# A change to a kernel

A Trainium2 kernel in raw Bass. Each change is traced through the code before it is run; then its result is given, and at the end why.

## The inputs

From the reference program:

~~~python
kernel_name = 'mk_decoder_preln_d1_seqx_r4_d2cd27'
~~~

The reference program's inputs, by name, type and shape:

~~~text
x: float32 [16, 256, 256]
ctx_2048: float32 [16, 256, 512]
mask_BxS2_fk1: float32 [16, 256]
L0_attn_w_qkv: float32 [1024, 256]
L0_attn_w_gated: float32 [512, 256]
L0_attn_w_proj: float32 [256, 512]
L0_attn_decay: float32 [8]
L0_xattn_W_src: float32 [512, 512]
L0_xattn_b_src: float32 [512]
L0_xattn_W_tgt: float32 [256, 256]
L0_xattn_b_tgt: float32 [256]
L0_xattn_W_out: float32 [256, 512]
L0_xattn_b_out: float32 [256]
L0_ffn_rw1: float32 [256, 256]
L0_ffn_rb1: float32 [256]
L0_ffn_rw2: float32 [256, 8]
L0_ffn_rb2: float32 [8]
L0_ffn_ew1: float32 [8, 256, 512]
L0_ffn_eb1: float32 [8, 512]
L0_ffn_ew2: float32 [8, 512, 256]
L0_ffn_eb2: float32 [8, 256]
~~~

## The kernel

This version passes the check below. Parts that the changes do not touch are left out, as marked.

~~~python
import concourse.bass as bass
from concourse import mybir
from contextlib import ExitStack
B, T, D, CTX = 16, 256, 256, 512
P = 128
NT = B * T // P
TPB = T // P
KD, KC = D // P, CTX // P
NH = 8
DV = 512 // NH
DH = D // NH
HPG = P // DH
KV = 512 // P
E, H = 8, 512
KH = H // P
SC = T + P
# ... lines 17 to 23 stand in the diff
X_ITEMS = (["act", "dve", "act", "dve"] + ["act"] * 5 + ["act", "dve"] * 2 + ["act"] * 4 + ["act", "dve"] * 2
           + ["act", "act", "dve", "dve", "dve"])
(X_V, X_Y, X_T2, X_Q, X_S, X_P, X_RS, X_U, X_RB, X_O, X_NK) = (
# ... lines 27 to 29 left out
R_BANKS, X_BANKS, Z_BANKS = 3, 4, 1
TOPK = 2
# ... lines 32 to 37 stand in the diff
SCALE = DH ** -0.5
def previous(items, n, ring):
# ... lines 40 to 44 left out
def build(nc, x, ctxT, maskrow, maskcol, wqkT, wvT, wgT, wpT, decay, wsT, bsk, bsv, wtT, bt, woT, bo,
# ... lines 46 to 54 left out
    with ctx:
        def sb(name, shape, dt=f32, stack=None):
            return (stack or ctx).enter_context(nc.sbuf_tensor(name, shape, dt))
        def sem(name):
            return ctx.enter_context(nc.semaphore(name))
        psum = ctx.enter_context(nc.psum_tensor("psum", [P, 8, BANK], f32))
        run = sb("run", [P, E])
        base = sb("base", [P, E])
        pad = sb("pad", [P, ROW])
        iota_t = sb("iota_t", [P, FT])
        parity = sb("parity", [P, FT])
# ... lines 66 to 76 left out
        t_pad = sb("t_pad", [P, FT])
        tab_f = sb("tab_f", [P, FT])
        before_t = sb("before_t", [P, FT])
# ... lines 80 to 86 stand in the diff
        ident = sb("ident", [P, P])
# ... lines 88 to 96 stand in the diff
        rot_a = s1("rot_a", [P, TPB, 2 * D])
        rot_b = s1("rot_b", [P, TPB, 2 * D])
        vc = s1("vc", [P, TPB, 512])
        gate = s1("gate", [P, KV, T])
# ... lines 101 to 142 stand in the diff
        ones1 = s1("ones1", [2, P])
        ones1b = s1("ones1b", [P, P], bf16)
        iota8 = s1("iota8", [P, E])
        xc = s1("xc", [P, TPB, D])
        before = s1("before", [P, P], bf16)
        onesb = s1("onesb", [P, P], bf16)
        xn3 = s1("xn3", [P, TPB, ROW])
        ids = s1("ids", [P, NT])
# ... lines 151 to 155 left out
        mhalf = s1("mhalf", [P, TPB * NH])
        before_f = R[:, 5, 0:P]
# ... lines 158 to 163 stand in the diff
        rsum = s1("rsum", [P, TPB, NH])
        rinv = s1("rinv", [P, TPB, NH])
# ... lines 166 to 175 left out
        wt = s1("wt", [P, TPB, TOPK])
# ... lines 177 to 183 left out
        two = ctx
# ... lines 185 to 190 stand in the diff
        hT = s2("hT", [P, 2, 2, KH * P], f32r)
        yo = s2("yo", [P, 4, D])
        w_part = s2("w_part", [P, 2, TOPK])
# ... lines 194 to 200 stand in the diff
        r_by_dve = sem("r_by_dve")
# ... lines 202 to 209 left out
        wvc_done = sem("wvc_done")
        setup = sem("setup")
        ones_s = sem("ones_s")
        setup2 = sem("setup2")
        neg_done = sem("neg_done")
        rotab = sem("rotab")
        rot = sem("rot")
# ... lines 217 to 222 stand in the diff
        r1_s = sem("r1_s")
# ... lines 224 to 229 left out
        phase1 = sem("phase1")
# ... lines 231 to 263 left out
        picked = sem("picked")
# ... lines 265 to 271 stand in the diff
        mrow_in = sem("mrow_in")
# ... lines 273 to 308 left out
        def hold(eng):
            eng.sem_inc(held, 1)
        def rbank(n):
            return psum[:, n % R_BANKS, :]
        def xbank(n):
            return psum[:, R_BANKS + n % X_BANKS, :]
# ... lines 315 to 320 stand in the diff
            xv = x.rearrange("(n p) d -> p n d", p=P)
            outv = out.rearrange("(n p) d -> p n d", p=P)
            def load(name, dst, src):
                sp.dma_start(dst, src).then_inc(ld[name], 16)
# ... lines 325 to 347 stand in the diff
            def store_x2(b):
                sp.wait_ge(xc_s, b + 1)
                sp.dma_start(outv[:, tiles(b), :], xc[:]).then_inc(x2_out, 16)
# ... lines 351 to 363 stand in the diff
                context(b)
                sp.wait_ge(xa_used, b + 1)
                load_x(b + 1)
                store_x2(b - 1)
            sp.wait_ge(x_filled, x_item(B - 2, X_V[1]))
# ... lines 369 to 371 left out
            def weights(e):
                for n, src in enumerate((ew1, ew2)):
                    sp.dma_start(w12[:, e, n, 1, :].bitcast(f32), src[:, e, :]).then_inc(w_in[e], 16)
            sp.wait_ge(*r_read(B - 1, R_RB + 1))
            for e in range(EARLY):
                weights(e)
            sp.wait_ge(*x_read(B - 1, X_O))
# ... lines 379 to 385 stand in the diff
                at = sp.value_load(run_i[0:1, e:e + 1], min_val=e * CAP, max_val=e * CAP + B * T)
                sp.dma_start(slot_in[bass.ds(at, P), :], pad[:]).then_inc(padded, 16)
            sp.dma_start(slot_in[E * CAP:ROWS, :], pad[:]).then_inc(padded, 16)
            sp.wait_ge(tab_s, 4)
            sp.wait_ge(padded, 16 * (E + 1))
# ... lines 391 to 401 left out
            with sp.Fori(2, FT // 2) as h:
                for slot in range(2):
# ... lines 404 to 406 left out
                    sp.wait_ge(picked, i - 1)
                    hold(sp)
                    load_tile(i, slot)
        @block.tensor
# ... lines 411 to 416 stand in the diff
                        last = nc.tensor.transpose(bank[:, c * T + t * P:c * T + (t + 1) * P],
                                                   src[:, t, c * P:(c + 1) * P], ident[:])
                return last
            def filled(ring, ins):
                ins.then_inc({"r": r_filled, "x": x_filled, "z": z_filled}[ring], 1)
            def r_xt(b):
                pe.wait_ge(xn_s[0], b * TPB + TPB)
                pe.wait_ge(*r_free(b, R_XT))
                filled("r", transpose_rows(rbank(R_XT), xn, KD))
            def r_qk(b):
# ... lines 427 to 448 stand in the diff
                pe.wait_ge(rot, TPB * (b + 1))
                for n in range(2):
                    pe.wait_ge(*r_free(b, R_QT + n))
                    filled("r", transpose_rows(rbank(R_QT + n), rot_a[:, :, n * D:(n + 1) * D], KD))
            def r_scores(b, h):
                if h == 0:
                    pe.wait_ge(*r_read(b, R_KT))
                pe.wait_ge(*r_free(b, R_S[h]))
                g, r = h // HPG, DH * (h % HPG)
                o = rbank(R_S[h])
                mm(o[:, 0:T], kT[r:r + DH, g, 0:P], qT[r:r + DH, g, :], True, True)
                filled("r", mm(o[:, T:SC], kT[r:r + DH, g, P:T], qT[r:r + DH, g, P:T], True, True))
            def r_out(b):
# ... lines 462 to 472 left out
            def r_var(b):
                pe.wait_ge(sq_done, 2 * (b + 1))
                pe.wait_ge(*r_free(b, R_VAR))
                for t in range(TPB):
                    for g in range(KV):
                        last = mm(rbank(R_VAR)[:, t * NH:(t + 1) * NH], sq[:, g, t * P:(t + 1) * P], sel64[:, g, :],
# ... lines 479 to 488 stand in the diff
                for n in range(2):
                    pe.wait_ge(*r_free(b, R_RB + n))
                    for j in range(2):
                        last = mm(rbank(R_RB + n)[:, j * T:(j + 1) * T], sel8[:, 2 * n + j, :], gr[:], True, True)
                    filled("r", last)
# ... lines 494 to 501 left out
            def x_t2(b):
                pe.wait_ge(xn_s[1], TPB * (b + 1))
# ... lines 504 to 522 stand in the diff
                for g in range(KD):
# ... lines 524 to 540 left out
            def x_probs(b, t, r):
# ... lines 542 to 544 left out
                for s in range(TPB):
                    for g in range(KD):
                        last = nc.tensor.transpose(xbank(n)[:, (s * KD + g) * P:(s * KD + g + 1) * P],
# ... lines 548 to 557 stand in the diff
                pe.wait_ge(*x_free(b, X_U))
                for h in range(NH):
# ... lines 560 to 570 left out
            def x_out(b):
                pe.wait_ge(*x_read(b, X_RB))
                pe.wait_ge(*x_free(b, X_O))
                for t in range(TPB):
                    o = xbank(X_O)[:, t * D:(t + 1) * D]
# ... lines 576 to 582 stand in the diff
                pe.wait_ge(*z_free(b, Z_T3))
                filled("z", transpose_rows(zbank, xn3, KD))
# ... lines 585 to 610 left out
            def turn(i, r, x, z):
# ... lines 612 to 655 left out
                if x: x_out(j)
# ... lines 657 to 678 stand in the diff
                for k in range(KD):
# ... lines 680 to 722 left out
            pe.sem_inc(xT_f, 2)
            pe.sem_inc(l1_f, 2)
# ... lines 725 to 731 stand in the diff
            step(1, 0, 1, out=False)
# ... lines 733 to 744 left out
        def _(dve):
# ... lines 746 to 754 left out
            def norm_rows(b, n, rows, dst):
                dve.wait_ge(rstd_s[n], b + 1)
                for t in range(TPB):
                    V.tensor_scalar(dst[:, t, :], rows[:, t, :], mv[:, n, t, 0:1], rstd[:, n, t:t + 1],
                                    ALU.subtract, ALU.mult).then_inc(xn_s[n], 1)
            def r_norm1a(b):
                dve.wait_ge(xa_in, 16 * (b + 1))
                norm_stats(b, 0, xa)
            def r_norm1b(b):
# ... lines 764 to 769 stand in the diff
                    p = rbank(R_QK + t)
                    V.tensor_tensor(rot_a[:, t, :], p, rc[:, t, :], ALU.mult).then_inc(rotab, 1)
# ... lines 772 to 777 left out
            def r_gate(b, n):
                dve.wait_ge(th_g, 2 * b + n + 1)
                V.scalar_tensor_tensor(gate[:, 2 * n:2 * n + 2, :].rearrange("p a s -> p (a s)"),
                                       gate[:, 2 * n:2 * n + 2, :].rearrange("p a s -> p (a s)"), 1.0,
                                       rbank(R_G[n]), ALU.add, ALU.mult).then_inc(r_by_dve, 1)
            def r_decay(b, heads):
                for h in heads:
                    dve.wait_ge(r_filled, r_item(b, R_S[h]))
                    V.tensor_tensor(R[:, h, :], rbank(R_S[h])[:, 0:SC], DM[:, h, :], ALU.mult
                                    ).then_inc(r_by_dve, 1)
            def r_z(b):
                for n in range(2):
                    dve.wait_ge(sq_done, 2 * b + n + 1)
                    V.tensor_tensor(gate[:, 2 * n:2 * n + 2, :].rearrange("p a s -> p (a s)"), rbank(R_O + n),
                                    gate[:, 2 * n:2 * n + 2, :].rearrange("p a s -> p (a s)"), ALU.mult
                                    ).then_inc(r_by_dve, 1)
            def r_var(b):
                dve.wait_ge(r_filled, r_item(b, R_VAR))
                V.tensor_scalar(gvt[:].rearrange("p t h -> p (t h)"), rbank(R_VAR)[:, 0:TPB * NH], EPS, 4.0,
                                ALU.add, ALU.mult).then_inc(r_by_dve, 1)
            def r_y(b):
                dve.wait_ge(*r_read(b, R_O + 1))
                for n in range(2):
                    dve.wait_ge(r_filled, r_item(b, R_RB + n))
                    V.tensor_tensor(yT[:, 2 * n:2 * n + 2, :].rearrange("p a s -> p (a s)"), rbank(R_RB + n),
                                    gate[:, 2 * n:2 * n + 2, :].rearrange("p a s -> p (a s)"), ALU.mult
                                    ).then_inc(r_by_dve, 1)
# ... lines 805 to 813 left out
            def x_k(b):
                dve.wait_ge(x_filled, x_item(b - 1, X_NK))
                dve.wait_ge(mrow_in, 16 * (b + 1))
                V.tensor_scalar(neg[:], mrow[:], 0.0, NEG, ALU.is_equal, ALU.mult).then_inc(neg_done, 1)
                for g in range(KD):
                    ins = V.scalar_tensor_tensor(k2T[:, g, :], xbank(X_NK)[:, g * T:(g + 1) * T], b_k[:, g:g + 1],
                                                 mrow[:], ALU.add, ALU.mult)
                ins.then_inc(x_by_dve, 1)
            def x_q(b):
                dve.wait_ge(x_filled, x_item(b, X_Q))
                for g in range(KD):
                    ins = V.scalar_tensor_tensor(q2T[:, g, :], xbank(X_Q)[:, g * T:(g + 1) * T], b_q[:, g:g + 1],
# ... lines 826 to 836 left out
            def x_probs(b, t, r):
                n = X_P[t] + r
                dve.wait_ge(x_filled, x_item(b, n))
                V.tensor_copy(pT[:, :, r::HPG, t * P:(t + 1) * P],
                              xbank(n).rearrange("p (s g t) -> p s g t", s=TPB, g=KD)).then_inc(x_by_dve, 1)
# ... lines 842 to 848 stand in the diff
                V.tensor_tensor(uT[:].rearrange("p g t -> p (g t)"), xbank(X_RB),
                                u_raw[:].rearrange("p g t -> p (g t)"), ALU.mult).then_inc(x_by_dve, 1)
            def x_x2(b):
                dve.wait_ge(x_filled, x_item(b, X_O))
# ... lines 853 to 915 left out
            def turn(i, r, x, z):
                j, k = i - 1, i - 2
# ... lines 918 to 923 stand in the diff
                if x: x_q(j)
                if r: r_gate(i, 0)
# ... lines 926 to 955 left out
            dve.sem_inc(x_by_dve, x_all_["dve"] - 1)
            dve.sem_inc(z_by_dve, z_all["dve"])
            V.memset(mhalf[:], -0.5)
            V.memset(ones1[:], 1.0).then_inc(ones_s, 1)
            dve.wait_ge(ones_s, 1)
# ... lines 961 to 966 stand in the diff
            dve.wait_ge(vmean_s, 1)
# ... lines 968 to 998 stand in the diff
            for e in range(4):
# ... lines 1000 to 1092 left out
        def _(act):
            A = nc.scalar
            def copy(dst, src, ring, name=None):
                A.activation(dst, src, ACT.Copy).then_inc({"r": r_by_act, "x": x_by_act, "z": z_by_act}[ring], 1)
            def flat(a):
# ... lines 1098 to 1104 stand in the diff
            def r_g(b, n):
                act.wait_ge(r_filled, r_item(b, R_G[n]))
                A.activation(flat(gate[:, 2 * n:2 * n + 2, :]), rbank(R_G[n]), ACT.Tanh, scale=0.5).then_inc(th_g, 1)
            def r_qkt(b):
                act.wait_ge(r_filled, r_item(b, R_QT))
                copy(flat(qT[:]), rbank(R_QT), "r")
                act.wait_ge(r_filled, r_item(b, R_KT))
                copy(flat(kT[:]), rbank(R_KT), "r")
            def r_sq(b):
                for n in range(2):
                    act.wait_ge(r_filled, r_item(b, R_O + n))
                    A.activation(flat(sq[:, 2 * n:2 * n + 2, :]), rbank(R_O + n), ACT.Square
# ... lines 1117 to 1123 stand in the diff
            def x_v(b, t):
                act.wait_ge(x_filled, x_item(b, X_V[t]))
                A.activation(v2[:, t, :], xbank(X_V[t])[:, 0:D], ACT.Copy, scale=mcol[:, bass.ds(b * TPB + t, 1)]
                             ).then_inc(x_by_act, 1)
            def x_exp(b, t, r):
# ... lines 1129 to 1132 left out
                for g in range(KD):
                    h = g * HPG + r
                    ins = A.activation(pr[:, h, :], xbank(n)[:, g * T:(g + 1) * T], ACT.Exp,
                                       bias=nmx[:, t, h:h + 1], scale=SCALE, accum_out=rsum[:, t, h:h + 1])
                ins.then_inc(x_by_act, 1)
            def x_probs(b, t, r):
                n = X_P[t] + r
                act.wait_ge(x_filled, x_item(b, n))
                for s in range(TPB):
                    ins = A.activation(pT[:, s, r::HPG, t * P:(t + 1) * P],
                                       xbank(n)[:, s * 2 * P:(s + 1) * 2 * P].rearrange("p (g t) -> p g t", g=KD),
                                       ACT.Copy)
# ... lines 1145 to 1151 stand in the diff
                act.wait_ge(z_filled, z_item(b, Z_T3))
                copy(flat(t3T[:]), zbank, "z")
            def z_r1(b):
                act.wait_ge(z_filled, z_item(b, Z_R1))
                for g in range(KD):
                    A.activation(r1th[:, g, :], zbank[:, g * T:(g + 1) * T], ACT.Tanh, bias=b_r1h[:, g:g + 1],
                                 scale=0.5)
                    ins = A.activation(r1[:, g, :], zbank[:, g * T:(g + 1) * T], ACT.Identity,
                                       bias=b_r1[:, g:g + 1])
# ... lines 1161 to 1164 left out
            def turn(i, r, x, z):
# ... lines 1166 to 1193 left out
            def high_weights(e):
                act.wait_ge(w_in[e], 2 * 16)
                for n in range(2):
                    A.activation(w12[:, e, n, 0, :], w12[:, e, n, 1, :].bitcast(f32), ACT.Copy).then_inc(hi_w, 1)
# ... lines 1198 to 1206 stand in the diff
            turn(B, False, True, True)
# ... lines 1208 to 1264 left out
        def _(pool):
            G = nc.gpsimd
            def root(b, n):
# ... lines 1268 to 1271 left out
                G.tensor_tensor(rstd[:, n, :], veps[:, n, :], mhalf[:, 0:TPB], ALU.pow).then_inc(rstd_s[n], 1)
            def rotate(b):
                for t in range(TPB):
                    pool.wait_ge(*r_read(b, R_QK + t))
                    G.tensor_tensor(rot_a[:, t, :], rot_a[:, t, :], rot_b[:, t, :], ALU.add).then_inc(rot, 1)
# ... lines 1277 to 1289 stand in the diff
                for t in range(TPB):
# ... lines 1291 to 1293 left out
            def turn(i, r, x, z):
                if r: root(i, 0)
                if x: root(i - 1, 1)
# ... lines 1297 to 1306 stand in the diff
            turn(B, False, True, True)
            turn(B + 1, False, False, True)
            pool.drain().then_inc(phase1, 1)
            def add_tile(i, half, k):
# ... lines 1311 to 1319 left out
                if not isinstance(i, int) or i > 1:
                    pool.wait_ge(added[1 - slot], others)
                    hold(pool)
                elif i == 1:
# ... lines 1324 to 1329 stand in the diff
                add_tile(k, k // 2, k)
            with pool.Fori(1, FT // 4) as turn:
# ... lines 1332 to 1336 left out
def shape_constants():
# ... lines 1338 to 1342 left out
    half = D // 2
# ... lines 1344 to 1352 left out
    rot_c = np.concatenate(cs, 1).reshape(TPB, P, 2 * D).transpose(1, 0, 2)
    rot_s = np.concatenate(sn, 1).reshape(TPB, P, 2 * D).transpose(1, 0, 2)
    delta = (np.arange(P)[:, None] == np.arange(T)).astype(f) * f(DH ** -0.5)
    v = np.arange(512).reshape(KV, P)
    head = v // DV
    sel64 = (head[:, :, None] == np.arange(NH)).astype(f).transpose(1, 0, 2) / f(DV)
    sel8 = (head[None] == np.arange(NH)[:, None, None]).astype(f)
# ... lines 1360 to 1366 stand in the diff
            "parity_in": np.tile(np.arange(FT) % 2, (P, 1)).astype(f),
            "ids_in": np.arange(B * T, dtype=f).reshape(NT, P).T,
            "base_in": np.tile(np.arange(E, dtype=f) * f(CAP), (P, 1))}
def kernel(**inputs):
# ... lines 1371 to 1375 left out
    def chunks(w):
        return w.reshape(w.shape[0] // P, P, w.shape[1]).transpose(1, 0, 2)
# ... lines 1378 to 1380 left out
    wsrc, bsrc = a["L0_xattn_W_src"], a["L0_xattn_b_src"]
    mask = a["mask_BxS2_fk1"]
    arrays = {
        "x": a["x"].reshape(B * T, D),
        "ctxT": a["ctx_2048"].reshape(B, T, KC, P).transpose(0, 3, 2, 1).reshape(B, P, KC * T),
        "maskrow": mask, "maskcol": mask.reshape(NT, P).T,
# ... lines 1387 to 1395 stand in the diff
        "ew2": a["L0_ffn_ew2"].reshape(E, KH, P, D).transpose(2, 0, 1, 3).reshape(P, E, KH * D), "eb2": a["L0_ffn_eb2"].reshape(P, E * D // P),
# ... lines 1397 to 1408 left out
~~~

## The check

Each version is built for the chip and then run in the instruction-level simulator with its race detector on. The run must end, and the outputs must be finite and agree with the reference within bounds. A version can fail by a data race, a semaphore race, a deadlock, NaN or inf, wrong values, a read of memory that it has not written, or a refusal by the build. The simulator fills memory that was never written with NaN and refuses most reads of bytes that still belong to an earlier tile. The race detector takes semaphore waits and drains, with what follows from them, as order. Queue order serves between TensorE's matmuls and transposes, except in the row-tile case below; on another engine it does not order a compute instruction's write after an earlier compute instruction's read, whatever the distance. It also counts as data races, when nothing orders them, two engines on one PSUM bank and 32-partition quadrant, reads included; two matmuls from different row tiles of one tiling mode into one bank and quadrant; and two Pool instructions in which different Q7 cores both read or both write the same 16 partitions, the cores being counted from each operand's start partition. A wait on an engine's compute instruction covers its earlier compute instructions. Most reads of SBUF or PSUM bytes last written under another tensor's name are refused, padding included.

## Change 1, to the kernel above

~~~diff
--- before.py
+++ after.py
@@ -17,7 +17,7 @@
 EPS = 1e-5
 BANK = 512
 NEG = -1e30
-R_ITEMS = (["act"] + ["dve"] * 3 + ["act"] * 3 + ["dve"] * 5 + ["act"] + ["dve"] * 4 + ["dve"] * 3 + ["act"]
+R_ITEMS = (["dve"] * 4 + ["act"] * 3 + ["dve"] * 5 + ["act"] + ["dve"] * 4 + ["dve"] * 3 + ["act"]
            + ["dve"] * 2)
 (R_XT, R_QK, R_G, R_QT, R_KT, R_V, R_S, R_O, R_VAR, R_GT, R_RB) = (
     0, 1, (3, 9), 4, 5, (6, 12), (7, 8, 10, 11, 13, 14, 15, 16), 17, 19, 20, 21)
@@ -32,6 +32,7 @@
 CAP = B * T + P
 FT = (TOPK * B * T + E * (P - 1)) // P
 FT += -FT % 4
+CONSTS = 17
 EARLY = 4
 ROWS = E * CAP + P
 C_ID, C_W, C_E, ROW = D, D + 1, D + 3, D + 4
@@ -80,7 +81,6 @@
         before_i = sb("before_i", [P, FT], i32)
         run_i = sb("run_i", [P, E], i32)
         tab = sb("tab", [P, 3, FT], i32)
-        bias = sb("bias", [2, E * (H + D)], f32r)
         b_raw = sb("b_raw", [P, E * (H + D) // P])
         b_parts = sb("b_parts", [P, 2, E * (H + D) // P], f32r)
         ones2 = sb("ones2", [2, P], f32r)
@@ -88,9 +88,9 @@
         one = ExitStack()
         def s1(name, shape, dt=f32):
             return sb(name, shape, dt, one)
-        w_qk = s1("w_qk", [P, KD, 2 * D])
-        w_vc = s1("w_vc", [P, KD, 512])
-        w_g = s1("w_g", [P, KD, 512])
+        w_qk = s1("w_qk", [P, 2, KD, 2 * D], f32r)
+        w_vc = s1("w_vc", [P, 2, KD, 512], f32r)
+        w_g = s1("w_g", [P, 2, KD, 512], f32r)
         rc = s1("rc", [P, TPB, 2 * D])
         rs = s1("rs", [P, TPB, 2 * D])
         DM = s1("DM", [P, NH, SC])
@@ -101,42 +101,49 @@
         R = s1("R", [P, NH, SC])
         sq = s1("sq", [P, KV, T])
         w_p = s1("w_p", [P, KV, D])
-        w_s = s1("w_s", [P, KC, 2 * D])
+        w_s = s1("w_s", [P, 2, KC, 2 * D], f32r)
         w_t = s1("w_t", [P, KD, D])
         w_o = s1("w_o", [P, 2 * KD, D])
         b_k = s1("b_k", [P, KD])
         b_q = s1("b_q", [P, KD])
         sel64 = s1("sel64", [P, KV, NH])
-        sel8 = s1("sel8", [NH, KV, P])
-        selh = s1("selh", [NH, KD, P])
+        sel8 = s1("sel8", [2 * NH, KV, P], f32r)
+        selh = s1("selh", [2 * NH, KD, P], f32r)
         xa = s1("xa", [P, TPB, D])
         xr = s1("xr", [P, TPB, D])
         xb = s1("xb", [P, TPB, D])
         xn = s1("xn", [P, TPB, D])
         xn2 = s1("xn2", [P, TPB, D])
-        xnT = s1("xnT", [P, KD, T])
+        xnT = s1("xnT", [P, 2, KD, T], f32r)
         qT = s1("qT", [P, KD, T])
         kT = s1("kT", [P, KD, T])
         yT = s1("yT", [P, KV, T])
         t2T = s1("t2T", [P, KD, T])
-        ctx_sb = s1("ctx_sb", [P, KC, T])
+        ctx_raw = s1("ctx_raw", [P, KC, T])
+        ctx_sb = s1("ctx_sb", [P, 2, KC, T], f32r)
         mrow = s1("mrow", [P, T])
         neg = s1("neg", [P, T], bf16)
         k2T = s1("k2T", [P, KD, T])
         q2T = s1("q2T", [P, KD, T])
         v2 = s1("v2", [P, TPB, D])
-        riT = s1("riT", [NH, T])
+        riT = s1("riT", [2 * NH, T], f32r)
         pr = s1("pr", [P, NH, T])
         pT = s1("pT", [P, TPB, NH, T])
+        pT_flat = pT[:].rearrange("p a h t -> p (a h t)")
+        qk_raw, g_raw, vc_raw = (pT_flat[:, n * KD * 512:(n + 1) * KD * 512] for n in range(3))
+        sel8_raw = pT_flat[0:2 * NH, 3 * KD * 512:3 * KD * 512 + KV * P]
+        selh_raw = pT_flat[0:2 * NH, 3 * KD * 512 + KV * P:3 * KD * 512 + (KV + KD) * P]
+        s_raw = pr[:].rearrange("p h t -> p (h t)")
         u_raw = s1("u_raw", [P, KD, T])
         uT = s1("uT", [P, KD, T])
-        gr = s1("gr", [NH, T])
+        gr = s1("gr", [2 * NH, T], f32r)
         w_r1 = s1("w_r1", [P, KD, D])
         w_r2 = s1("w_r2", [P, KD, E])
         b_r1 = s1("b_r1", [P, KD])
         b_r1h = s1("b_r1h", [P, KD])
-        b_v = s1("b_v", [1, D])
-        b_o = s1("b_o", [1, D])
+        b_vo_raw = s1("b_vo_raw", [P, 2 * D // P])
+        b_vo_parts = s1("b_vo_parts", [P, 2, 2 * D // P], f32r)
+        b_vo = s1("b_vo", [2, 2 * D], f32r)
         b_r2 = s1("b_r2", [1, E])
         mcol = s1("mcol", [P, NT])
         dec = s1("dec", [P, NH])
@@ -158,6 +165,8 @@
         w_v = R[:, 0:3, :].rearrange("p h s -> p (h s)")[:, 0:KD * 512].rearrange("p (k v) -> p k v", k=KD)
         gvt = s1("gvt", [P, TPB, NH])
         grt = s1("grt", [P, TPB, NH])
+        gr_parts = s1("gr_parts", [P, TPB, 2, NH], f32r)
+        ri_parts = s1("ri_parts", [P, TPB, 2, NH], f32r)
         delta_sb = R[:, 4, 0:T]
         mx = s1("mx", [P, 2, NH])
         nmx = s1("nmx", [P, 2, NH])
@@ -185,6 +194,7 @@
         def s2(name, shape, dt=f32):
             return sb(name, shape, dt, two)
         w12 = s2("w12", [P, E, 2, 2, KD * H], f32r)
+        bias = s2("bias", [2, E * (H + D)], f32r)
         xt = s2("xt", [P, 2, ROW])
         xT = s2("xT", [P, 2, 2, KD * P], f32r)
         hid = s2("hid", [P, 2, H])
@@ -194,7 +204,7 @@
         w_tile = s2("w_tile", [P, FT])
         id_tile = s2("id_tile", [P, FT])
         yi = s2("yi", [P, 4], u32)
-        ld = {n: sem("ld_" + n) for n in ("x", "const", "wqk", "wv", "wg", "wp", "ws", "wt", "wo", "r", "ffn")}
+        ld = {n: sem("ld_" + n) for n in ("ident", "rot", "decay", "const", "wqk", "wv", "wg", "wp", "ws", "wt", "wo", "r", "r2", "ffn")}
         r_filled = sem("r_filled")
         x_filled = sem("x_filled")
         r_by_act = sem("r_by_act")
@@ -217,6 +227,17 @@
         th_g = sem("th_g")
         sq_done = sem("sq_done")
         gr_s = sem("gr_s")
+        grt_s = sem("grt_s")
+        rinv_s = sem("rinv_s")
+        xnT_hi = sem("xnT_hi")
+        ctx_hi = sem("ctx_hi")
+        ctx_lo = sem("ctx_lo")
+        vraw_s = sem("vraw_s")
+        const_hi = sem("const_hi")
+        const_lo = sem("const_lo")
+        sel_s = sem("sel_s")
+        bvo_s = sem("bvo_s")
+        bvo_in = sem("bvo_in")
         mx_s = sem("mx_s")
         nmx_s = sem("nmx_s")
         ri_s = sem("ri_s")
@@ -265,7 +286,6 @@
         yi_s = sem("yi_s")
         b_parts_s = sem("b_parts_s")
         bias_in = sem("bias_in")
-        bias_s = sem("bias_s")
         added = [sem(f"added{n}") for n in range(2)]
         freed = sem("freed")
         ctx_in = sem("ctx_in")
@@ -315,6 +335,7 @@
         zbank = psum[:, R_BANKS + X_BANKS, :]
         def tiles(b):
             return bass.ds(b * TPB, TPB)
+        C_QK, C_G, C_V, C_S = 1, 2, 3, 4
         block = ctx.enter_context(nc.Block())
         @block.sync
         def _(sp):
@@ -325,23 +346,28 @@
             def load_x(b):
                 sp.dma_start(xa[:], xv[:, tiles(b), :]).then_inc(xa_in, 16)
             load_x(0)
-            for dst, src in ((ident, ident_in), (rc, rot_c), (rs, rot_s), (dec, decay.partition_broadcast(P)),
-                             (sel64, sel64_in), (sel8, sel8_in), (selh, selh_in), (iota8, iota_in), (before_f, before_in), (base, base_in), (mcol, maskcol),
-                             (b_k, bsk), (b_q, bt), (b_r1, rb1), (b_v, bsv), (b_o, bo), (b_r2, rb2), (pad, pad_in), (ids, ids_in),
-                             (iota_t, iota_t_in), (parity, parity_in)):
-                load("const", dst[:], src)
-            load("const", delta_sb, delta)
-            load("wqk", w_qk[:], wqkT)
+            load("ident", ident[:], ident_in)
+            load("wqk", qk_raw.rearrange("p (k f) -> p k f", k=KD), wqkT)
+            load("rot", rc[:], rot_c)
+            load("rot", rs[:], rot_s)
+            load("wg", g_raw.rearrange("p (k f) -> p k f", k=KD), wgT)
             load("wv", w_v, wvT)
-            load("wg", w_g[:], wgT)
-            load("wp", w_p[:], wpT)
-            load("ws", w_s[:], wsT)
-            load("wt", w_t[:], wtT)
-            load("wo", w_o[:], woT)
-            load("r", w_r1[:], rw1)
-            load("r", w_r2[:], rw2)
+            load("decay", dec[:], decay.partition_broadcast(P))
+            load("decay", delta_sb, delta)
+            consts = [(sel64[:], sel64_in), (sel8_raw.rearrange("p (g v) -> p g v", g=KV), sel8_in), (before_f, before_in),
+                      (selh_raw.rearrange("p (g v) -> p g v", g=KD), selh_in), (iota8[:], iota_in), (base[:], base_in), (mcol[:], maskcol),
+                      (b_k[:], bsk), (b_q[:], bt), (b_r1[:], rb1), (b_vo_raw[:, 0:D // P], bsv),
+                      (b_vo_raw[:, D // P:], bo), (b_r2[:], rb2), (pad[:], pad_in), (ids[:], ids_in),
+                      (iota_t[:], iota_t_in), (parity[:], parity_in)]
+            assert len(consts) == CONSTS
+            for dst, src in consts[0:3]:
+                load("const", dst, src)
+            load("ws", s_raw.rearrange("p (k f) -> p k f", k=KC), wsT)
+            for dst, src in consts[3:]:
+                load("const", dst, src)
+            load("r2", w_r2[:], rw2)
             def context(b):
-                sp.dma_start(ctx_sb[:], ctxT[bass.ds(b, 1)].rearrange("a p f -> (a p) f")
+                sp.dma_start(ctx_raw[:], ctxT[bass.ds(b, 1)].rearrange("a p f -> (a p) f")
                              .rearrange("p (c s) -> p c s", c=KC)).then_inc(ctx_in, 16)
                 sp.dma_start(mrow[:], maskrow[bass.ds(b, 1)].rearrange("a s -> (a s)").partition_broadcast(P)
                              ).then_inc(mrow_in, 16)
@@ -351,13 +377,12 @@
             context(0)
             sp.wait_ge(xa_used, 1)
             load_x(1)
-            n1 = E * H // P
-            load("ffn", b_raw[:, 0:n1], eb1)
-            load("ffn", b_raw[:, n1:], eb2)
-            sp.wait_ge(b_parts_s, 2)
-            for part in range(2):
-                sp.dma_start(bias[part:part + 1, 0:E * H].bitcast(f32), b_parts[:, part, 0:n1].bitcast(f32)).then_inc(bias_in, 16)
-                sp.dma_start(bias[part:part + 1, E * H:].bitcast(f32), b_parts[:, part, n1:].bitcast(f32)).then_inc(bias_in, 16)
+            load("wp", w_p[:], wpT)
+            load("wt", w_t[:], wtT)
+            load("wo", w_o[:], woT)
+            load("r", w_r1[:], rw1)
+            load("ffn", b_raw[:, 0:E * H // P], eb1)
+            load("ffn", b_raw[:, E * H // P:], eb2)
             with sp.Fori(1, B - 1) as b:
                 sp.wait_ge(x_filled, x_item(b - 1, X_V[1]))
                 sp.wait_ge(*x_read(b - 1, X_Q))
@@ -379,7 +404,7 @@
             for e in range(EARLY, E):
                 weights(e)
             store_x2(B - 1)
-            sp.wait_ge(ld["const"], 22 * 16)
+            sp.wait_ge(ld["const"], CONSTS * 16)
             sp.dma_start(out[B * T:B * T + P, :], pad[:, 0:D]).then_inc(x2_out, 16)
             sp.wait_ge(pads_s, 1)
             for e in range(E):
@@ -411,6 +436,13 @@
         def _(pe):
             def mm(o, l, r, first, last):
                 return nc.tensor.matmul(o, l, r, start=first, stop=last)
+            PAIRS = ((0, 0), (0, 1), (1, 0))
+            def product(o, chunks, left, right, ends=True):
+                for k in range(chunks):
+                    for n, (a, w) in enumerate(PAIRS):
+                        last = mm(o, left(k, a), right(k, w), k == 0 and n == 0,
+                                  ends and k == chunks - 1 and n == 2)
+                return last
             def transpose_rows(bank, src, chunks):
                 for c in range(chunks):
                     for t in range(TPB):
@@ -427,22 +459,23 @@
                 pe.wait_ge(*r_read(b, R_XT))
                 for t in range(TPB):
                     pe.wait_ge(*r_free(b, R_QK + t))
-                    for k in range(KD):
-                        last = mm(rbank(R_QK + t), xnT[:, k, t * P:(t + 1) * P], w_qk[:, k, :], k == 0, k == KD - 1)
+                    last = product(rbank(R_QK + t), KD, lambda k, a: xnT[:, a, k, t * P:(t + 1) * P],
+                                   lambda k, a: w_qk[:, a, k, :])
                     filled("r", last)
             def r_v(b, t, half):
                 if half == 0:
                     pe.wait_ge(*r_free(b, R_V[t]))
-                last = mm(rbank(R_V[t]), xnT[:, half, t * P:(t + 1) * P], w_vc[:, half, :], half == 0, half == KD - 1)
+                for n, (a, w) in enumerate(PAIRS):
+                    last = mm(rbank(R_V[t]), xnT[:, a, half, t * P:(t + 1) * P], w_vc[:, w, half, :],
+                              half == 0 and n == 0, half == KD - 1 and n == 2)
                 if half == KD - 1:
                     filled("r", last)
             def r_g(b, n, half):
                 if half == 0:
                     pe.wait_ge(*r_free(b, R_G[n]))
                 g = 2 * n + half
-                for k in range(KD):
-                    last = mm(rbank(R_G[n])[:, half * T:(half + 1) * T], w_g[:, k, g * P:(g + 1) * P],
-                              xnT[:, k, :], k == 0, k == KD - 1)
+                last = product(rbank(R_G[n])[:, half * T:(half + 1) * T], KD,
+                               lambda k, a: w_g[:, a, k, g * P:(g + 1) * P], lambda k, a: xnT[:, a, k, :])
                 if half == 1:
                     filled("r", last)
             def r_qkt(b):
@@ -479,10 +512,11 @@
                                   g == 0, g == KV - 1)
                 filled("r", last)
             def r_gt(b):
-                pe.wait_ge(gr_s, b + 1)
+                pe.wait_ge(gr_s, 2 * (b + 1))
                 pe.wait_ge(*r_free(b, R_GT))
                 for t in range(TPB):
-                    last = nc.tensor.transpose(rbank(R_GT)[0:NH, t * P:(t + 1) * P], grt[:, t, :], ident[:])
+                    last = nc.tensor.transpose(rbank(R_GT)[0:2 * NH, t * P:(t + 1) * P],
+                                               gr_parts[:, t].rearrange("p a h -> p (a h)").bitcast(f32), ident[:])
                 filled("r", last)
             def r_rb(b):
                 pe.wait_ge(*r_read(b, R_GT))
@@ -504,19 +538,18 @@
                 pe.wait_ge(*x_free(b, X_T2))
                 filled("x", transpose_rows(xbank(X_T2), xn2, KD))
             def x_k(b):
-                pe.wait_ge(ctx_in, 16 * (b + 1))
+                pe.wait_ge(ctx_lo, b + 1)
                 pe.wait_ge(*x_free(b - 1, X_NK))
                 for g in range(KD):
-                    for k in range(KC):
-                        last = mm(xbank(X_NK)[:, g * T:(g + 1) * T], w_s[:, k, g * P:(g + 1) * P], ctx_sb[:, k, :],
-                                  k == 0, k == KC - 1)
+                    last = product(xbank(X_NK)[:, g * T:(g + 1) * T], KC,
+                                   lambda k, a: w_s[:, a, k, g * P:(g + 1) * P], lambda k, a: ctx_sb[:, a, k, :])
                 filled("x", last)
             def x_v(b, t):
                 pe.wait_ge(*x_free(b, X_V[t]))
                 o = xbank(X_V[t])[:, 0:D]
-                for k in range(KC):
-                    mm(o, ctx_sb[:, k, t * P:(t + 1) * P], w_s[:, k, D:2 * D], k == 0, False)
-                filled("x", mm(o, ones1[0:1, :], b_v[:], False, True))
+                product(o, KC, lambda k, a: ctx_sb[:, a, k, t * P:(t + 1) * P], lambda k, a: w_s[:, a, k, D:2 * D],
+                        ends=False)
+                filled("x", mm(o, ones2[:], b_vo[:, 0:D], False, True))
             def x_q(b):
                 pe.wait_ge(*x_read(b, X_T2))
                 pe.wait_ge(*x_free(b, X_Q))
@@ -548,10 +581,11 @@
                                                    pr[:, g * HPG + r, s * P:(s + 1) * P], ident[:])
                 filled("x", last)
             def x_u(b):
-                pe.wait_ge(ri_s, b + 1)
+                pe.wait_ge(ri_s, 2 * (b + 1))
                 pe.wait_ge(*x_free(b, X_RS))
                 for t in range(TPB):
-                    last = nc.tensor.transpose(xbank(X_RS)[0:NH, t * P:(t + 1) * P], rinv[:, t, :], ident[:])
+                    last = nc.tensor.transpose(xbank(X_RS)[0:2 * NH, t * P:(t + 1) * P],
+                                               ri_parts[:, t].rearrange("p a h -> p (a h)").bitcast(f32), ident[:])
                 filled("x", last)
                 pe.wait_ge(*x_read(b, X_P[1] + 2))
                 pe.wait_ge(*x_read(b, X_P[1] + 3))
@@ -576,7 +610,7 @@
                     for k in range(2 * KD):
                         src = t2T if k < KD else uT
                         mm(o, src[:, k % KD, t * P:(t + 1) * P], w_o[:, k, :], k == 0, False)
-                    last = mm(o, ones1[0:1, :], b_o[:], False, True)
+                    last = mm(o, ones2[:], b_vo[:, D:2 * D], False, True)
                 filled("x", last)
             def z_t3(b):
                 pe.wait_ge(xn_s[2], TPB * (b + 1))
@@ -657,22 +691,45 @@
                 if r: r_gt(i)
                 if r: x_k(i)
                 if r: r_rb(i)
-            for n, k in (("const", 22), ("wqk", 1), ("wv", 1), ("wg", 1), ("wp", 1)):
+            pe.wait_ge(ld["ident"], 16)
+            pe.sem_inc(x_filled, len(X_ITEMS) - 1)
+            r_xt(0)
+            pe.wait_ge(const_lo, C_QK)
+            r_qk(0)
+            pe.wait_ge(const_lo, C_G)
+            r_g(0, 0, 0)
+            r_g(0, 0, 1)
+            r_qkt(0)
+            pe.wait_ge(const_lo, C_V)
+            r_v(0, 0, 0)
+            r_v(0, 0, 1)
+            r_scores(0, 0)
+            r_g(0, 1, 0)
+            r_scores(0, 1)
+            r_g(0, 1, 1)
+            r_scores(0, 2)
+            r_scores(0, 3)
+            r_v(0, 1, 0)
+            r_v(0, 1, 1)
+            for h in range(4, NH):
+                r_scores(0, h)
+            r_out(0)
+            pe.wait_ge(ld["const"], CONSTS * 16)
+            r_var(0)
+            r_gt(0)
+            pe.wait_ge(const_lo, C_S)
+            x_k(0)
+            pe.wait_ge(sel_s, 2)
+            r_rb(0)
+            for n, k in (("wp", 1), ("wt", 1), ("wo", 1), ("r", 1)):
                 pe.wait_ge(ld[n], 16 * k)
-            pe.wait_ge(setup, 1)
-            pe.wait_ge(wvc_done, KD)
-            pe.wait_ge(ld["ws"], 16)
-            pe.sem_inc(x_filled, len(X_ITEMS) - 1)
-            turn(0, True, False, False)
-            for n, k in (("wt", 1), ("wo", 1), ("r", 2)):
-                pe.wait_ge(ld[n], 16 * k)
+            pe.wait_ge(bvo_in, 4 * 16)
             turn(1, True, True, False)
             with pe.Fori(2, B) as i:
                 turn(i, True, True, True)
             turn(B, False, True, True)
             turn(B + 1, False, False, True)
             pe.drain().then_inc(phase1, 1)
-            PAIRS = ((0, 0), (0, 1), (1, 0))
             def turn_rows(i, half, slot):
                 pe.wait_ge(xt_in[slot], 16 * (half + 1))
                 pe.wait_ge(xT_lo, done(i - 2))
@@ -725,7 +782,7 @@
             pe.sem_inc(hT_f, 2)
             pe.sem_inc(l2_f, 2)
             pe.wait_ge(tab_s, 4)
-            pe.wait_ge(bias_s, 1)
+            pe.wait_ge(bias_in, 4 * 16)
             turn_rows(0, 0, 0)
             pe.wait_ge(lo_w, 2 * E)
             step(0, 0, 0, out=False, turned=False)
@@ -764,6 +821,11 @@
                 if not isinstance(b, int) or b > 0:
                     dve.wait_ge(r_filled, r_item(b - 1, R_XT))
                 norm_rows(b, 0, xa, xn)
+            def r_low(b):
+                dve.wait_ge(xnT_hi, b + 1)
+                V.tensor_tensor(xnT[:, 1].rearrange("p c s -> p (c s)"), rbank(R_XT),
+                                xnT[:, 0].rearrange("p c s -> p (c s)").bitcast(f32), ALU.subtract
+                                ).then_inc(r_by_dve, 1)
             def r_rotate(b):
                 for t in range(TPB):
                     dve.wait_ge(r_filled, r_item(b, R_QK + t))
@@ -842,7 +904,12 @@
             def x_rinv(b):
                 dve.wait_ge(*x_read(b, X_S[1][3]))
                 V.reciprocal(rinv[:].rearrange("p t h -> p (t h)"), rsum[:].rearrange("p t h -> p (t h)")
-                             ).then_inc(ri_s, 1)
+                             ).then_inc(rinv_s, 1)
+                dve.wait_ge(rinv_s, b + 1)
+                V.tensor_copy(ri_parts[:, :, 0, :], rinv[:]).then_inc(ri_s, 1)
+                dve.wait_ge(ri_s, 2 * b + 1)
+                V.tensor_tensor(ri_parts[:, :, 1, :], rinv[:], ri_parts[:, :, 0, :].bitcast(f32), ALU.subtract
+                                ).then_inc(ri_s, 1)
             def x_u(b):
                 dve.wait_ge(*x_read(b, X_U))
                 dve.wait_ge(x_filled, x_item(b, X_RB))
@@ -918,6 +985,7 @@
                 if r: r_norm1a(i)
                 if r: r_norm1b(i)
                 if x: x_x1(j)
+                if r: r_low(i)
                 if x: x_norm2(j)
                 if z: z_r1(k)
                 if r: r_rotate(i)
@@ -961,6 +1029,16 @@
             V.tensor_copy(ones2[:], ones1[0:2, :])
             V.memset(ones1b[:], 1.0)
             V.memset(onesb[:], 1.0).then_inc(setup, 1)
+            def low_const(n, w, raw):
+                dve.wait_ge(const_hi, n)
+                flat_w = w.rearrange("p a k f -> p a (k f)")
+                V.tensor_tensor(flat_w[:, 1], raw, flat_w[:, 0].bitcast(f32), ALU.subtract
+                                ).then_inc(const_lo, 1)
+            r_norm1a(0)
+            r_norm1b(0)
+            low_const(C_QK, w_qk[:], qk_raw)
+            r_low(0)
+            low_const(C_G, w_g[:], g_raw)
             dve.wait_ge(ld["wv"], 16)
             V.tensor_reduce(vmean[:].rearrange("p k h -> p (k h)"), w_v.rearrange("p k (h j) -> p (k h) j", h=NH), AX.X,
                             ALU.add).then_inc(vmean_s, 1)
@@ -968,31 +1046,48 @@
             V.tensor_scalar(vmean[:], vmean[:], 1.0 / DV, None, ALU.mult).then_inc(vmean_s, 1)
             dve.wait_ge(vmean_s, 2)
             for k in range(KD):
-                V.tensor_tensor(w_vc[:, k, :].rearrange("p (h j) -> p h j", h=NH),
+                V.tensor_tensor(vc_raw[:, k * 512:(k + 1) * 512].rearrange("p (h j) -> p h j", h=NH),
                                 w_v[:, k, :].rearrange("p (h j) -> p h j", h=NH),
                                 vmean[:, k, :].unsqueeze(2).to_broadcast([P, NH, DV]), ALU.subtract
                                 ).then_inc(wvc_done, 1)
-            dve.wait_ge(ld["const"], 22 * 16)
-            dve.wait_ge(ld["r"], 32)
-            V.tensor_copy(run[:], base[:])
-            V.tensor_copy(before[:], before_f)
-            V.tensor_scalar(b_r1h[:], b_r1[:], 0.5, None, ALU.mult)
-            V.tensor_scalar(w_r2[:], w_r2[:], 0.5, None, ALU.mult).then_inc(setup2, 1)
+            dve.wait_ge(ld["rot"], 2 * 16)
+            r_rotate(0)
+            low_const(C_V, w_vc[:], vc_raw)
+            dve.wait_ge(ld["decay"], 2 * 16)
             for h in range(NH):
                 V.tensor_tensor_scan(DM[:, h, 0:T], dec[:, h:h + 1].to_broadcast([P, T]), delta_sb, 0.0,
                                      ALU.mult, ALU.add).then_inc(dm_scan, 1)
             dve.wait_ge(dm_scan, NH)
             V.tensor_copy(DM[:, :, T:SC], DM[:, :, 0:P]).then_inc(dm_done, 1)
             dve.wait_ge(dm_done, 1)
-            turn(0, True, False, False)
+            r_gate(0, 0)
+            dve.wait_ge(ld["const"], CONSTS * 16)
+            dve.wait_ge(ld["r2"], 16)
+            V.tensor_copy(run[:], base[:])
+            V.tensor_copy(before[:], before_f).then_inc(setup2, 1)
+            V.tensor_scalar(b_r1h[:], b_r1[:], 0.5, None, ALU.mult)
+            V.tensor_scalar(w_r2[:], w_r2[:], 0.5, None, ALU.mult).then_inc(setup2, 1)
+            dve.wait_ge(setup2, 2)
+            r_decay(0, (0, 1))
+            r_gate(0, 1)
+            r_decay(0, range(2, NH))
+            V.tensor_copy(sel8[:].rearrange("p g v -> p (g v)"), sel8_raw).then_inc(sel_s, 1)
+            V.tensor_copy(selh[:].rearrange("p g v -> p (g v)"), selh_raw).then_inc(sel_s, 1)
+            r_z(0)
+            r_var(0)
+            low_const(C_S, w_s[:], s_raw)
+            V.tensor_copy(b_vo_parts[:, 0, :], b_vo_raw[:]).then_inc(bvo_s, 1)
+            dve.wait_ge(bvo_s, 1)
+            V.tensor_tensor(b_vo_parts[:, 1, :], b_vo_raw[:], b_vo_parts[:, 0, :].bitcast(f32), ALU.subtract
+                            ).then_inc(bvo_s, 1)
+            x_k(0)
+            r_y(0)
             dve.wait_ge(ld["ffn"], 2 * 16)
             V.tensor_copy(b_parts[:, 0, :], b_raw[:]).then_inc(b_parts_s, 1)
             dve.wait_ge(b_parts_s, 1)
             V.tensor_tensor(b_parts[:, 1, :], b_raw[:], b_parts[:, 0, :].bitcast(f32), ALU.subtract
                             ).then_inc(b_parts_s, 1)
             turn(1, True, True, False)
-            dve.wait_ge(bias_in, 4 * 16)
-            V.tensor_copy(bias[:], bias[:].bitcast(f32)).then_inc(bias_s, 1)
             with dve.Fori(2, B) as i:
                 turn(i, True, True, True)
             turn(B, False, True, True)
@@ -1098,7 +1193,7 @@
                 return a.rearrange("p c s -> p (c s)")
             def r_xt(b):
                 act.wait_ge(r_filled, r_item(b, R_XT))
-                copy(flat(xnT[:]), rbank(R_XT), "r")
+                A.activation(flat(xnT[:, 0]), rbank(R_XT), ACT.Copy).then_inc(xnT_hi, 1)
             def r_v(b, t):
                 act.wait_ge(r_filled, r_item(b, R_V[t]))
                 copy(vc[:, t, :], rbank(R_V[t]), "r")
@@ -1117,7 +1212,7 @@
                                  ).then_inc(sq_done, 1)
             def r_gt(b):
                 act.wait_ge(r_filled, r_item(b, R_GT))
-                copy(gr[:], rbank(R_GT)[0:NH, 0:T], "r")
+                copy(gr[:], rbank(R_GT)[0:2 * NH, 0:T], "r")
             def x_t2(b):
                 act.wait_ge(x_filled, x_item(b, X_T2))
                 copy(flat(t2T[:]), xbank(X_T2), "x")
@@ -1145,7 +1240,7 @@
                 ins.then_inc(x_by_act, 1)
             def x_u(b):
                 act.wait_ge(x_filled, x_item(b, X_RS))
-                copy(riT[:], xbank(X_RS)[0:NH, 0:T], "x")
+                copy(riT[:], xbank(X_RS)[0:2 * NH, 0:T], "x")
                 act.wait_ge(x_filled, x_item(b, X_U))
                 copy(flat(u_raw[:]), xbank(X_U), "x")
             def z_t3(b):
@@ -1198,9 +1293,24 @@
             act.sem_inc(r_by_act, r_all["act"])
             act.sem_inc(x_by_act, x_all_["act"])
             act.sem_inc(z_by_act, z_all["act"])
-            act.wait_ge(ld["const"], 22 * 16)
-            act.wait_ge(setup2, 1)
-            turn(0, True, False, False)
+            def high_const(w, raw, sem_, count):
+                act.wait_ge(sem_, count)
+                flat_w = w.rearrange("p a k f -> p a (k f)")
+                A.activation(flat_w[:, 0], raw, ACT.Copy).then_inc(const_hi, 1)
+            high_const(w_qk[:], qk_raw, ld["wqk"], 16)
+            r_xt(0)
+            high_const(w_g[:], g_raw, ld["wg"], 16)
+            high_const(w_vc[:], vc_raw, wvc_done, KD)
+            r_g(0, 0)
+            r_qkt(0)
+            r_v(0, 0)
+            r_g(0, 1)
+            high_const(w_s[:], s_raw, ld["ws"], 16)
+            r_v(0, 1)
+            r_sq(0)
+            r_gt(0)
+            act.wait_ge(ld["const"], CONSTS * 16)
+            act.wait_ge(setup2, 2)
             turn(1, True, True, False)
             with act.Fori(2, B) as i:
                 turn(i, True, True, True)
@@ -1277,13 +1387,29 @@
             def groups(b):
                 pool.wait_ge(*r_read(b, R_VAR))
                 G.tensor_tensor(grt[:].rearrange("p t h -> p (t h)"), gvt[:].rearrange("p t h -> p (t h)"),
-                                mhalf[:], ALU.pow).then_inc(gr_s, 1)
+                                mhalf[:], ALU.pow).then_inc(grt_s, 1)
+                pool.wait_ge(grt_s, b + 1)
+                hold(pool)
+                G.tensor_copy(gr_parts[:, :, 0, :], grt[:]).then_inc(gr_s, 1)
+                pool.wait_ge(gr_s, 2 * b + 1)
+                G.tensor_tensor(gr_parts[:, :, 1, :], grt[:], gr_parts[:, :, 0, :].bitcast(f32), ALU.subtract
+                                ).then_inc(gr_s, 1)
             def keep_x(b):
                 pool.wait_ge(xn_s[0], TPB * (b + 1))
                 if not isinstance(b, int) or b > 0:
                     pool.wait_ge(*x_read(b - 1, X_Y))
                 hold(pool)
                 G.tensor_copy(xr[:], xa[:]).then_inc(xa_used, 1)
+            def split_context(b):
+                pool.wait_ge(ctx_in, 16 * (b + 1))
+                hold(pool)
+                G.tensor_copy(ctx_sb[:, 0].rearrange("p c s -> p (c s)"),
+                              ctx_raw[:].rearrange("p c s -> p (c s)")).then_inc(ctx_hi, 1)
+                pool.wait_ge(ctx_hi, b + 1)
+                G.tensor_tensor(ctx_sb[:, 1].rearrange("p c s -> p (c s)"),
+                                ctx_raw[:].rearrange("p c s -> p (c s)"),
+                                ctx_sb[:, 0].rearrange("p c s -> p (c s)").bitcast(f32), ALU.subtract
+                                ).then_inc(ctx_lo, 1)
             def scatter(b):
                 pool.wait_ge(pos_s, b + 1)
                 hold(pool)
@@ -1297,10 +1423,16 @@
                 if r: keep_x(i)
                 if r: rotate(i)
                 if z: scatter(i - 2)
+                if r: split_context(i)
                 if r: groups(i)
                 if x: root(i - 1, 2)
             pool.wait_ge(setup, 1)
             turn(0, True, False, False)
+            pool.wait_ge(bvo_s, 2)
+            for part in range(2):
+                for n in range(2):
+                    pool.dma_start(b_vo[part:part + 1, n * D:(n + 1) * D],
+                                   b_vo_parts[:, part, n * D // P:(n + 1) * D // P]).then_inc(bvo_in, 16)
             turn(1, True, True, False)
             with pool.Fori(2, B) as i:
                 turn(i, True, True, True)
@@ -1324,6 +1456,11 @@
                     pool.wait_ge(added[0], 16)
                 G.indirect_dma_start(out[:, :], bass.IndirectOffsetOnAxis(ap=yi[:, k:k + 1], axis=0),
                                      yo[:, k, :], None, compute_op=ALU.add).then_inc(added[slot], 16)
+            pool.wait_ge(phase1, 4)
+            pool.wait_ge(b_parts_s, 2)
+            for part in range(2):
+                pool.dma_start(bias[part:part + 1, 0:E * H], b_parts[:, part, 0:E * H // P]).then_inc(bias_in, 16)
+                pool.dma_start(bias[part:part + 1, E * H:], b_parts[:, part, E * H // P:]).then_inc(bias_in, 16)
             pool.sem_inc(freed, 4)
             pool.wait_ge(x2_out, 16 * (B + 1))
             for k in range(4):
@@ -1360,7 +1497,7 @@
     selh = ((np.arange(D) // DH).reshape(1, KD, P) == np.arange(NH)[:, None, None]).astype(f)
     iota = np.tile(np.arange(E, dtype=f), (P, 1))
     return {"rot_c": rot_c, "rot_s": rot_s, "delta": delta, "ident_in": np.eye(P, dtype=f),
-            "sel64_in": sel64, "sel8_in": sel8, "selh_in": selh, "iota_in": iota,
+            "sel64_in": sel64, "sel8_in": np.concatenate([sel8, sel8]), "selh_in": np.concatenate([selh, selh]), "iota_in": iota,
             "iota_t_in": np.tile(np.arange(FT, dtype=f), (P, 1)),
             "before_in": np.triu(np.ones((P, P), f), 1),
             "pad_in": np.where(np.arange(ROW)[None, :] == C_ID, B * T + np.arange(P)[:, None], 0).astype(f),
@@ -1387,9 +1524,9 @@
         "wqkT": chunks(np.concatenate([halves(wqkv[0:D]), halves(wqkv[D:2 * D])], 0).T),
         "wvT": chunks(wqkv[2 * D:].T), "wgT": chunks(a["L0_attn_w_gated"].T), "wpT": chunks(a["L0_attn_w_proj"].T),
         "decay": a["L0_attn_decay"], "wsT": chunks(wsrc.T), "bsk": bsrc[0:D].reshape(KD, P).T,
-        "bsv": bsrc[D:].reshape(1, D), "wtT": chunks(a["L0_xattn_W_tgt"].T),
+        "bsv": bsrc[D:].reshape(P, D // P), "wtT": chunks(a["L0_xattn_W_tgt"].T),
         "bt": a["L0_xattn_b_tgt"].reshape(KD, P).T, "woT": chunks(a["L0_xattn_W_out"].T),
-        "bo": a["L0_xattn_b_out"].reshape(1, D), "rw1": chunks(a["L0_ffn_rw1"]),
+        "bo": a["L0_xattn_b_out"].reshape(P, D // P), "rw1": chunks(a["L0_ffn_rw1"]),
         "rb1": a["L0_ffn_rb1"].reshape(KD, P).T, "rw2": chunks(a["L0_ffn_rw2"]), "rb2": a["L0_ffn_rb2"].reshape(1, E),
         "ew1": a["L0_ffn_ew1"].reshape(E, KD, P, H).transpose(2, 0, 1, 3).reshape(P, E, KD * H),
         "eb1": a["L0_ffn_eb1"].reshape(P, E * H // P),
~~~

### Trace

1. Hunks in order.
 - R_ITEMS: item 0 (R_XT) moves from act to dve. CONSTS = 17.
 - SBUF: `bias` moves from ctx to the phase-2 stack. w_qk, w_vc, w_g, w_s, xnT and ctx_sb become f32r hi/lo pairs, with raw copies in pT, pr and ctx_raw. sel8, selh, gr and riT get 16 rows. b_v and b_o become b_vo. gr_parts and ri_parts are new.
 - Semaphores: ld is split up; grt_s, rinv_s, xnT_hi, ctx_hi/lo, const_hi/lo, sel_s and bvo_* are added; bias_s is removed.
 - SP: loads are reordered. wp, wt, wo and r now follow `xa_used`, and the bias DMAs leave.
 - PE: three-term `product`, 16-row transposes, turn 0 written out.
 - DVE: r_low, low_const, split rinv, turn 0 written out. ACT: high_const, turn 0 written out.
 - Pool: split groups, split_context, b_vo and bias DMAs. Host: stacked selectors and reshaped biases.

2. Do the items keep their order? The list reads 0-3 dve (XT, QK, QK, G0), 4-6 act, 7-11 dve, 12 act, 13-19 dve, 20 act, 21-22 dve. DVE turn 0 increments r_by_dve through r_low, two rotates, gate 0, decay 0 and 1, gate 1, decay 2-7, two z, var, two y. That is the item order. ACT gives QT, KT, V0, V1, GT. Both match.

3. Is bank 0 free of a conflict on R_XT? ACT copies after r_filled and raises xnT_hi. DVE `wait_ge(xnT_hi, b + 1)` then reads the bank and raises r_by_dve. PE's r_qk and the next user of the bank wait for that. Could ACT overwrite xnT[:, 0] for b+1 while PE or DVE reads b? ACT waits for the fill of R_XT(b+1), which PE issues after r_qk(b) waited for r_low(b) and after all its matmuls of b. Ordered.

4. Startup cycle?
 - ACT hi 1 needs wqk; r_xt(0) needs DVE norm(0), which needs x and Pool root (setup is raised before the norm).
 - DVE low 1, r_low, low 2 (const_hi 2), then wvc_done. ACT hi 3 waits for wvc_done 2, and DVE does not wait for hi 3 until after r_rotate(0).
 - PE r_qk waits const_lo 1 and r_g waits 2. Rotation needs Pool keep_x and rotate. r_v waits 3.
 - ACT hi 4 precedes r_v(0,1) and needs only ws. DVE low 4 follows r_var(0).
 - Pool split_context(0) needs ctx_in from SP's context(0), which precedes the `xa_used` wait. groups(0) then feeds r_gt(0). PE x_k(0) needs const_lo 4 and ctx_lo 1; r_rb needs sel_s 2, raised earlier on DVE.

 Each wait has a source ahead of it.

5. const count: 3 + 14 tuples = 17, loads of 16 each, so 272 equals `CONSTS * 16`. rot 2, decay 2, ws, wp, wt, wo, r and r2 one each, ffn 2. All thresholds are full totals, so no mixed increments on ld can meet a wait early.

6. Raw views. pT holds 2*8*256 = 4096 elements; the raws take 3072 + 512 + 256 = 3840. pr holds 2048 = 4*512. Can turn 1 overwrite them too early? pr and pT are written after x_filled from PE. PE waited const_lo 4 (itself behind const_hi 4) and sel_s 2, so ACT and DVE reads are done. The views belong to pT and pr, the same names as their writers.

7. R aliases: w_v in R[:, 0:3], delta in R[:, 4], before_f in R[:, 5]. DVE's r_decay(0) writes R on the engine that read them, and queue order does not cover that. `wait_ge(dm_done, 1)` and `wait_ge(setup2, 2)` cover the earlier DVE reads. The suspicion closes.

8. PE lost `wait_ge(setup, 1)`. Who orders ones2 and onesb? DVE writes both before raising const_lo, and a wait on an engine's compute instruction covers its earlier compute instructions. w_r2's scaling precedes sel_s. ACT waits setup2 2 for b_r1h.

9. ctx_sb reuse. context(b) is issued after x_filled V[1] of b-1, so PE has finished x_k and x_v of b-1. Pool waits ctx_in before writing ctx_sb. ctx_raw's overwrite comes after PE passed ctx_lo b, so Pool's reads are done. In a middle turn i = 5, Pool's split waits for x_v(4) and x_q(4). groups(5) follows it, and only r_gt(5), printed after x_out(4), needs that. No cycle from printed lines.

10. groups and rinv, b = 0: gr_s goes 1, 2; PE waits 2; b = 15 gives 32. grt rewrite for b+1 follows r_var(b+1), behind r_y(b), behind PE's r_rb(b), which follows r_gt(b). rinv: DVE x_u waits for the X_RB fill, behind PE's ri_s wait, so both DVE reads finish before the next reciprocal. The transposed order (a h) matches selectors stacked twice; K = 16 at partition 0.

11. b_vo and bias: f32r to f32r DMAs. The Trainium skill's DMA page says a float32r destination always casts and that cast is for GpSimd only; both are issued from Pool. Shapes: [128, 2] to [1, 256] and [128, 32] to [1, 4096], partition-major, matching reshape(P, ...). PE waits 64 on each semaphore.

12. Aliasing of phase 2. w12 takes 131072 bytes, 16384 per expert. The first stack now runs w_qk..w_g 24576, rc and rs to 32768, DM 45056, rot 53248, vc 57344, gate 61440, R 73728. Four early experts end at 65536, inside R: all r-path data, dead after R_RB+1 of B-1. Experts 4-7 reach 131072, inside t2T (132240 by this count), dead after X_O. bias occupies 131072-155648, written only after `wait_ge(phase1, 4)`. xc lies near 188K, beyond it. The phase1 increments of DVE and ACT are in left-out lines.

13. Space. Growth of the first stack: 12288 + 8192 + 2048 + 8192 plus small ones, about 30.9 KB; ctx gives back 24576. Printed tensors reach roughly 193 KB, with left-out ones and about 11 KB of ctx bringing it near 212,300 of about 212,800. Left-out lines prevent an exact total, so this stays the largest open risk.

14. Values. hi·hi + hi·lo + lo·hi keeps near fp32 accuracy. In x_v the group ends on ones2 times b_vo, hi plus lo. Each bank's group is complete before another start in that bank, so cleared bits lose nothing.

15. Weighing: no printed line yields a race, cycle or bad value. The riskiest new access is the DVE write of R over w_v and before_f in turn 0, closed by `dve.wait_ge(setup2, 2)`. The space total is the residual doubt. The forecast is a pass.

Verdict before the run: it passes the check (chance of passing: 77 in 100).

### Result

The version passed the check.

## Why change 1 passed

A near version failed with a semaphore race:

~~~text
SemaphoreRace: DVE (I-3473) waits for semaphore $111 ld_r >= 16, which can be met by SP (I-79) (incremented it to 16) and also by SP (I-87) (incremented it to 32): on hardware the wait may pass after either.
~~~

From that version to this one:

~~~diff
--- before.py
+++ after.py
@@ -205,5 +205,5 @@
         id_tile = s2("id_tile", [P, FT])
         yi = s2("yi", [P, 4], u32)
-        ld = {n: sem("ld_" + n) for n in ("ident", "rot", "decay", "const", "wqk", "wv", "wg", "wp", "ws", "wt", "wo", "r", "ffn")}
+        ld = {n: sem("ld_" + n) for n in ("ident", "rot", "decay", "const", "wqk", "wv", "wg", "wp", "ws", "wt", "wo", "r", "r2", "ffn")}
         r_filled = sem("r_filled")
         x_filled = sem("x_filled")
@@ -366,5 +366,5 @@
             for dst, src in consts[3:]:
                 load("const", dst, src)
-            load("r", w_r2[:], rw2)
+            load("r2", w_r2[:], rw2)
             def context(b):
                 sp.dma_start(ctx_raw[:], ctxT[bass.ds(b, 1)].rearrange("a p f -> (a p) f")
@@ -722,5 +722,5 @@
             pe.wait_ge(sel_s, 2)
             r_rb(0)
-            for n, k in (("wp", 1), ("wt", 1), ("wo", 1), ("r", 2)):
+            for n, k in (("wp", 1), ("wt", 1), ("wo", 1), ("r", 1)):
                 pe.wait_ge(ld[n], 16 * k)
             pe.wait_ge(bvo_in, 4 * 16)
@@ -1063,5 +1063,5 @@
             r_gate(0, 0)
             dve.wait_ge(ld["const"], CONSTS * 16)
-            dve.wait_ge(ld["r"], 16)
+            dve.wait_ge(ld["r2"], 16)
             V.tensor_copy(run[:], base[:])
             V.tensor_copy(before[:], before_f).then_inc(setup2, 1)
~~~

The easiest place to break was the early `w_r2` load. DVE scales `w_r2` in its written-out turn 0, long before anything needs `w_r1`, and SP issues `load("r", w_r1[:], rw1)` only after `sp.wait_ge(xa_used, 1)`, without waiting for DVE's use.

In the near version both loads incremented `ld_r`, and DVE waited with `dve.wait_ge(ld["r"], 16)`, half of the final 32. The message says this wait "can be met by SP (I-79)" and also by SP (I-87). These are the `w_r2` and `w_r1` loads, in that order: they are the only two loads on `ld_r`, and SP issues `w_r2` first.

The deciding rule is in the message: a wait that either of two unordered increments can meet is a race. The Trainium skill's DMA page gives the hardware side: a DMA's 16 increments come from engines that finish independently, so two DMAs in flight on one semaphore can make up 16 before the first has landed. DVE could then scale stale `w_r2` bytes; that outcome is not run.

Here `load("r2", w_r2[:], rw2)` has its own semaphore and `dve.wait_ge(ld["r2"], 16)` is its full total. PE waits for `r` at 16, also its full total. Other partial-looking groups hold too: `rot` and `decay` are waited at 32, `const` at 17 × 16 = 272, `ffn` at 32, `bvo_in` and `bias_in` at 64.

The trace in hindsight. Step 5 decided it: it counted `r` and `r2` as one load each and found every `ld` threshold a full total, which is exactly what the near version lacked. Step 15 named the write over `R` as the riskiest access instead; that place is also sound.

The recount gives the same 272 for `const`, 3840 of 4096 elements in `pT`, `bias` at 131072 to 155648, and 30720 bytes of main growth.

Step 12 left DVE's and ACT's `phase1` increments open, and step 13 left the space total open, both on left-out lines. The pass settles both for the build and the simulator, not for the chip. The claim in step 3 about all of a turn's matmuls also leans partly on left-out turn lines.

To carry over. When loads are reordered so that one tensor of a shared DMA semaphore is needed early, check that each wait on that semaphore counts every load on it, except those ordered after the wait or after the completion of the loads that the wait counts.
